# A change to a kernel

A Trainium2 kernel in raw Bass. Each change is traced through the code before it is run; then its result is given, and at the end why.

## The inputs

From the reference program:

~~~python
kernel_name = 'mk_dlrm_tower_d1_rec_r8_c971e3'
~~~

The reference program's inputs, by name, type and shape:

~~~text
dense_ctx: float32 [512, 16]
ids: int32 [512, 32]
tbl_0: float32 [12500, 32]
tbl_1: float32 [1000, 32]
tbl_2: float32 [1000, 32]
tbl_3: float32 [12500, 32]
tbl_4: float32 [125000, 32]
tbl_5: float32 [125000, 32]
tbl_6: float32 [125000, 32]
tbl_7: float32 [12500, 32]
tbl_8: float32 [1250, 32]
tbl_9: float32 [12500, 32]
tbl_10: float32 [12500, 32]
tbl_11: float32 [125000, 32]
tbl_12: float32 [125000, 32]
tbl_13: float32 [1250, 32]
tbl_14: float32 [12500, 32]
tbl_15: float32 [125000, 32]
tbl_16: float32 [12500, 32]
tbl_17: float32 [1250, 32]
tbl_18: float32 [1250, 32]
tbl_19: float32 [125000, 32]
tbl_20: float32 [1250, 32]
tbl_21: float32 [1250, 32]
tbl_22: float32 [1000, 32]
tbl_23: float32 [1250, 32]
tbl_24: float32 [1250, 32]
tbl_25: float32 [1250, 32]
tbl_26: float32 [1250, 32]
tbl_27: float32 [1000, 32]
tbl_28: float32 [1000, 32]
tbl_29: float32 [1000, 32]
tbl_30: float32 [1000, 32]
tbl_31: float32 [1000, 32]
W_top1: float32 [272, 512]
b_top1: float32 [512]
W_top2: float32 [512, 256]
b_top2: float32 [256]
W_top3: float32 [256, 1]
L0_rec_filter_0: float32 [1, 1024, 128]
L0_rec_filter_1: float32 [1, 4096, 128]
~~~

## The kernel

This version passes the check below. Lines that stand in the diff are not repeated here, as marked.

~~~python
from contextlib import ExitStack
import concourse.bass as bass
from concourse import mybir
F32 = mybir.dt.float32
F32R = mybir.dt.float32r
I32 = mybir.dt.int32
U32 = mybir.dt.uint32
ALU = mybir.AluOpType
ACT = mybir.ActivationFunctionType
AX = mybir.AxisListType
P = 128
FIELDS = 32
DIM = 32
MAPS = 128
GROUPS = 4
PER_GROUP = DIM // GROUPS
HALF = PER_GROUP // 2
COLS = HALF * P
HQ, HI = 8, 4
MQ, MJ = 16, 8
SHIFTS = 16
ST = 4
NJ = 3
CJ = MJ - NJ
# ... lines 25 to 33 stand in the diff
    B = ids.shape[0]
    TILES = B // P
    STRIPS = TILES * 2 * GROUPS
    CTX = dense_t.shape[0]
    N1, N2 = w_top1.shape[1], w_top2.shape[1]
    M1, M2 = N1 // P, N2 // P
    x_rows = nc.dram_tensor("x_rows", [STRIPS, 2 * FIELDS, COLS], F32).ap()
    cur0_rows = nc.dram_tensor("cur0_rows", [2, MAPS, COLS], F32).ap()
    with ExitStack() as ctx:
        def sb(name, shape, dt=F32):
            return ctx.enter_context(nc.sbuf_tensor(name, shape, dt))
        def psum(name, shape):
            return ctx.enter_context(nc.psum_tensor(name, shape, F32))
        def sem(name):
            return ctx.enter_context(nc.semaphore(name))
        ids_sb = sb("ids_sb", [P, TILES, FIELDS], I32)
        emb = sb("emb", [P, TILES * FIELDS * DIM])
        ident = sb("ident", [P, P])
        xt = sb("xt", [P, 2, COLS])
        w0 = sb("w0", [P, ST, MAPS])
        w0_far = sb("w0_far", [3 * FIELDS, MAPS], F32R)
        w1_sb = sb("w1_sb", [P, HI, NJ, MAPS])
        w1_hi = sb("w1_hi", [P, HI, CJ, MAPS], F32R)
        w1_lo = sb("w1_lo", [P, HI, CJ, MAPS], F32R)
        x_shift = sb("x_shift", [P, ST, COLS])
        x_four = sb("x_four", [P, COLS])
# ... lines 60 to 75 stand in the diff
        w0a, w0b = z[:, 0, :, 0:MAPS], z[:, 1, :, 0:MAPS]
        w0_far_raw = z[0:3 * FIELDS, 0, 0, MAPS:2 * MAPS]
        w1_raw = z_whole[:].rearrange("p r i c -> p (r i c)")[:, 0:HI * CJ * MAPS].rearrange(
            "p (i j n) -> p i j n", i=HI, n=MAPS)
        h1, h2, y_sb = z[:, 0, 0:M1, 0:B], z[:, 1, 0:M2, 0:B], z_whole[0:1, 0, 0, 0:B]
        pooled = emb[:, 0:2 * B].rearrange("p (l b) -> p l b", l=2)
        wt1 = emb[:, 2 * B:2 * B + 2 * N1].rearrange("p (k n) -> p k n", k=2)
# ... lines 83 to 89 stand in the diff
        ps_top = ps_rep
        ids_in = sem("ids_in")
        ident_in = sem("ident_in")
        w0_in = sem("w0_in")
        w1_in = sem("w1_in")
        w1_raw_in = sem("w1_raw_in")
        top_in = sem("top_in")
        gathered = [sem(f"gathered{t}") for t in range(TILES)]
        w_high = sem("w_high")
        w_ready = sem("w_ready")
        x_turned = sem("x_turned")
        x_copied = sem("x_copied")
        x_stored = [sem(f"x_stored{s}") for s in range(2)]
        shift_in = sem("shift_in")
        rep_in = [sem(f"rep_in{s}") for s in range(2)]
        cur0_rep_in = [sem(f"cur0_rep_in{s}") for s in range(2)]
        z_ready = sem("z_ready")
# ... lines 107 to 126 stand in the diff
        y_stored = sem("y_stored")
# ... lines 128 to 156 stand in the diff
            return z_index(STRIPS if isinstance(a, int) and a == STRIPS else 1, k) % RING
        block = ctx.enter_context(nc.Block())
        @block.gpsimd
        def _(pool):
            def gather(t):
                tile = emb[:, t * FIELDS * DIM:(t + 1) * FIELDS * DIM].rearrange("p (f d) -> p f d", d=DIM)
                for f in range(FIELDS):
                    nc.gpsimd.indirect_dma_start(
                        out=tile[:, f, :], out_offset=None, in_=tables[f],
# ... lines 166 to 226 stand in the diff
                s = half_tile % 2
                sp.wait_ge(x_copied, half_tile + 1)
                strips = x_rows[half_tile * GROUPS:(half_tile + 1) * GROUPS]
# ... lines 230 to 235 stand in the diff
                sp.wait_ge(cur0_stored, (a + 1) * DMA)
                rows = cur0_rows[s].rearrange("(q j) c -> q (j c)", j=MJ)
                sp.dma_start(
# ... lines 239 to 244 stand in the diff
                for a, src, step_h, step_s in ((w0a, w0_wide, 2 * FIELDS + 1, 1),
                                               (w0b, w0_tall, FIELDS + 1, FIELDS)):
                    sp.dma_start(
                        a[sq * FIELDS:(sq + 1) * FIELDS],
                        bass.AP(src.tensor, ST * sq * step_s * MAPS,
                                [[step_h * MAPS, FIELDS], [step_s * MAPS, ST], [1, MAPS]]),
                    ).then_inc(w0_in, DMA)
            sp.dma_start(w0_far_raw, bass.AP(w0_wide.tensor, SHIFTS * MAPS,
                                             [[0, 3], [(2 * FIELDS + 1) * MAPS, FIELDS], [1, MAPS]]),
                         ).then_inc(w0_in, DMA)
            w1_v = w1.rearrange("o (hq i mq jm) n -> (o hq) mq i (jm n)", hq=HQ, i=HI, mq=MQ)
            for hq in range(HQ):
                rows = slice(hq * MQ, (hq + 1) * MQ)
                sp.dma_start(w1_raw[rows].rearrange("p i j n -> p i (j n)"),
                             w1_v[hq, :, :, NJ * MAPS:]).then_inc(w1_raw_in, DMA)
# ... lines 260 to 271 stand in the diff
            sp.dma_start(wt1_ctx, w_top1[2 * P:2 * P + CTX]).then_inc(top_in, DMA)
            sp.dma_start(wt2, w_top2.rearrange("(k p) n -> p k n", p=P)).then_inc(top_in, DMA)
            with nc.allow_non_contiguous_dma(reason="a few hundred bias and column words"):
                sp.dma_start(wt3[:], w_top3.rearrange("(k p) o -> p (k o)", p=P)).then_inc(top_in, DMA)
# ... lines 276 to 284 stand in the diff
        @block.scalar
        def _(act):
            def copy_x(t):
                for s in range(2):
# ... lines 289 to 390 stand in the diff
                nc.scalar.activation(h1[:, m, :], ps_top[:, m % 2, 0:B], ACT.Relu,
                                     bias=bt1[:, m:m + 1]).then_inc(top_act, 1)
            for m in range(M2):
                act.wait_ge(top_sum, M1 + m + 1)
                nc.scalar.activation(h2[:, m, :], ps_top[:, m % 2, 0:B], ACT.Relu,
                                     bias=bt2[:, m:m + 1]).then_inc(top_act, 1)
            act.wait_ge(top_sum, M1 + M2 + 1)
            nc.scalar.copy(y_sb, ps_top[0:1, 0, 0:B]).then_inc(top_act, 1)
        @block.vector
# ... lines 400 to 454 stand in the diff
            nc.vector.tensor_tensor(w0[:], w0a, w0b, ALU.add).then_inc(w_ready, 1)
            dve.wait_ge(w_high, 1)
            low = slice(FIELDS, 2 * FIELDS)
            nc.vector.tensor_tensor(w0_far[low], w0_far_raw[low], w0_far[low],
                                    ALU.subtract).then_inc(w_ready, 1)
            dve.wait_ge(w_high, 2)
# ... lines 461 to 473 stand in the diff
                pe.wait_ge(gathered[t], FIELDS * DMA)
# ... lines 475 to 484 stand in the diff
                early = a if isinstance(a, int) else STRIPS
# ... lines 486 to 511 stand in the diff
                    last.then_inc(halves_used if halved else z_used, 1)
            def step(a, s):
                layer1(a, s)
                layer2(a - 1, 1 - s)
            pe.wait_ge(ident_in, DMA)
            turn_x(0)
            pe.wait_ge(w_ready, 4)
            layer1(0, 0)
            pe.wait_ge(w1_in, HQ * DMA)
            for a in range(1, TURN_STEP + TILES):
                if a > TURN_STEP:
                    turn_x(a - TURN_STEP)
                step(a, a % 2)
            with pe.Fori(3, STRIPS // 2 - 1) as k:
                step(2 * k + 1, 1)
                step(2 * k + 2, 0)
            step(STRIPS - 1, 1)
            layer2(STRIPS - 1, 1)
            pe.wait_ge(top_in, TOP_DMAS * DMA)
            pe.wait_ge(folded, 4 * TILES)
            for m in range(M1):
                cols = slice(m * P, (m + 1) * P)
                if m >= 2:
                    pe.wait_ge(top_act, m - 1)
                bank = ps_top[:, m % 2, 0:B]
                nc.tensor.matmul(bank, wt1[:, 0, cols], pooled[:, 0, :], start=True, stop=False)
                nc.tensor.matmul(bank, wt1[:, 1, cols], pooled[:, 1, :], start=False, stop=False)
                nc.tensor.matmul(bank, wt1_ctx[:, cols], ctx_sb, start=False, stop=True).then_inc(top_sum, 1)
            for m in range(M2):
                pe.wait_ge(top_act, M1)
                for k in range(M1):
                    last = nc.tensor.matmul(ps_top[:, m % 2, 0:B], wt2[:, k, m * P:(m + 1) * P], h1[:, k, :],
                                            start=(k == 0), stop=(k == M1 - 1))
                last.then_inc(top_sum, 1)
            pe.wait_ge(top_act, M1 + M2)
            for k in range(M2):
                last = nc.tensor.matmul(ps_top[0:1, 0, 0:B], wt3[:, k:k + 1], h2[:, k, :],
                                        start=(k == 0), stop=(k == M2 - 1))
            last.then_inc(top_sum, 1)
def kernel(**inputs):
    import numpy as np
    import concourse.bacc as bacc
    from concourse.bass_utils import run_bass_kernel_spmd
    nc = bacc.Bacc("TRN2", target_bir_lowering=False, num_devices=1)
    arrays = {}
    def dram_in(name, a):
        a = np.ascontiguousarray(a)
        arrays[name] = a
        return nc.dram_tensor(name, a.shape, mybir.dt.from_np(a.dtype), kind="ExternalInput").ap()
    filter_0 = np.asarray(inputs["L0_rec_filter_0"]).reshape(FIELDS, FIELDS, MAPS)
    dense_t = dram_in("dense_t", np.asarray(inputs["dense_ctx"]).T)
    ids = dram_in("ids_in", inputs["ids"])
    tables = [dram_in(f"tbl_{f}", inputs[f"tbl_{f}"]) for f in range(FIELDS)]
    top = [dram_in(n, inputs[n]) for n in ("W_top1", "b_top1", "W_top2", "b_top2", "W_top3")]
    w0_wide = dram_in("w0_wide", np.concatenate([filter_0, filter_0], axis=1))
    w0_tall = dram_in("w0_tall", np.concatenate([filter_0, filter_0], axis=0))
    w1 = dram_in("w1", inputs["L0_rec_filter_1"])
    identity = dram_in("identity", np.eye(P, dtype=np.float32))
    out = nc.dram_tensor("y", (inputs["ids"].shape[0], 1), F32, kind="ExternalOutput").ap()
    build_cin_tower(nc, dense_t, ids, tables, *top, w0_wide, w0_tall, w1, identity, out)
    r = run_bass_kernel_spmd(nc, [arrays], core_ids=[0])
    return r.results[0]["y"]
~~~

## The check

Each version is built for the chip and then run in the instruction-level simulator with its race detector on. The run must end, and the outputs must be finite and agree with the reference within bounds. A version can fail by a data race, a semaphore race, a deadlock, NaN or inf, wrong values, a read of memory that it has not written, or a refusal by the build. The simulator fills memory that was never written with NaN and refuses most reads of bytes that still belong to an earlier tile.

## Change 1, to the kernel above

~~~diff
--- before.py
+++ after.py
@@ -25,9 +25,10 @@
 NATIVE = NJ + 1
 ORDER = [(True, 0), (False, 0), (True, 1), (False, 1), (True, 2), (False, 2), (True, 3), (True, 4)]
 RING = 2
-BANKS = 2
-POOL_HALVES = 4
-POOL_FROM = 4
+DEEP = 3
+PASSES = 1 + MJ
+BANKS = 3
+POOL_FROM = 5
 DMA = 16
 def build_cin_tower(nc: bass.Bass, dense_t, ids, tables, w_top1, b_top1, w_top2, b_top2, w_top3,
                     w0_wide, w0_tall, w1, identity, out):
@@ -60,16 +61,14 @@
         x_far = sb("x_far", [3 * FIELDS, COLS])
         x_rep = sb("x_rep", [P, 2, HI, COLS])
         cur0 = sb("cur0", [P, 2, COLS])
-        cur1 = sb("cur1", [P, 2, COLS])
         cur0_rep = sb("cur0_rep", [P, 2, MJ, COLS])
         z = sb("z", [P, RING, HI, COLS])
-        z_whole = sb("z_whole", [P, RING, HI, COLS])
-        z_hi = sb("z_hi", [P, 2, HI, COLS], F32R)
-        z_lo = sb("z_lo", [P, 2, HI, COLS], F32R)
+        z_whole = sb("z_whole", [P, DEEP, HI, COLS])
+        z_hi = sb("z_hi", [P, DEEP, HI, COLS], F32R)
+        z_lo = sb("z_lo", [P, RING, HI, COLS], F32R)
         far_whole = sb("far_whole", [3 * FIELDS, COLS])
         far = sb("far", [3 * FIELDS, COLS], F32R)
         acc = sb("acc", [P, 2, COLS])
-        zero = sb("zero", [P, 1])
         wt3 = sb("wt3", [P, M2])
         bt1 = sb("bt1", [P, M1])
         bt2 = sb("bt2", [P, M2])
@@ -83,7 +82,7 @@
         wt2 = emb[:, 2 * B + 2 * N1:2 * B + 2 * N1 + M1 * N2].rearrange("p (k n) -> p k n", k=M1)
         at = 2 * B + 2 * N1 + M1 * N2
         wt1_ctx, ctx_sb = emb[0:CTX, at:at + N1], emb[0:CTX, at + N1:at + N1 + B]
-        ps_x = psum("ps_x", [P, 2, COLS])
+        ps_x = psum("ps_x", [P, COLS])
         ps0 = psum("ps0", [P, 2, COLS])
         ps1 = psum("ps1", [P, 2, COLS])
         ps_rep = psum("ps_rep", [P, BANKS, COLS])
@@ -107,20 +106,19 @@
         z_used = sem("z_used")
         whole_ready = sem("whole_ready")
         hi_ready = sem("hi_ready")
-        rep_ready = sem("rep_ready")
+        passed = sem("passed")
         lo_ready = sem("lo_ready")
         pool_lo_ready = sem("pool_lo_ready")
         halves_used = sem("halves_used")
         far_whole_ready = sem("far_whole_ready")
         far_hi_ready = sem("far_hi_ready")
         far_ready = sem("far_ready")
+        pool_far_ready = sem("pool_far_ready")
         l0_done = sem("l0_done")
         cur0_ready = sem("cur0_ready")
         cur0_stored = sem("cur0_stored")
-        cur1_ready = sem("cur1_ready")
         acc0_done = sem("acc0_done")
         acc1_done = sem("acc1_done")
-        zeroed = sem("zeroed")
         folded = sem("folded")
         top_sum = sem("top_sum")
         top_act = sem("top_act")
@@ -128,29 +126,49 @@
         W0_DMAS = 2 * SHIFTS // ST + 1
         TOP_DMAS = 7
         SHIFT_DMAS = 3
+        TAKE_PLACE = 3
         TURN_STEP = 3
-        assert NATIVE % RING == 0 and MJ % BANKS == 0
-        def halved_slot(s, k):
+        assert NATIVE % RING == 0 and PASSES % BANKS == 0
+        def is_number(a, below):
+            return isinstance(a, int) and a < below
+        def lo_slot(s, k):
             return (CJ * s + k) % RING
-        def by_pool(c, k):
-            return k < POOL_HALVES and not (isinstance(c, int) and c < POOL_FROM)
+        def last_in(c, k, buffers):
+            if k >= buffers:
+                return c, k - buffers
+            return c - 1, max(x for x in range(CJ) if x % buffers == k)
         def wait_halved(eng, c, k):
-            if by_pool(c, k):
-                eng.wait_ge(pool_lo_ready, POOL_HALVES * (c - POOL_FROM) + k + 1)
-            elif isinstance(c, int) and c < POOL_FROM:
+            if is_number(c + 1, POOL_FROM):
                 eng.wait_ge(lo_ready, CJ * c + k + 1)
             else:
-                eng.wait_ge(lo_ready, CJ * POOL_FROM + (CJ - POOL_HALVES) * (c - POOL_FROM) + k - POOL_HALVES + 1)
+                eng.wait_ge(pool_lo_ready, CJ * (c + 1 - POOL_FROM) + k + 1)
         def wait_product(eng, c, p):
             halved, k = ORDER[p]
             if halved:
                 eng.wait_ge(whole_ready, CJ * c + k + 1)
             else:
                 eng.wait_ge(z_ready, z_index(c + 1, k + 1) + 1)
+        def wait_taken(eng, a, place):
+            if place == 0:
+                eng.wait_ge(far_whole_ready, a + 1)
+            else:
+                wait_product(eng, a - 1, place - 1)
+        def pass_index(a, place):
+            if isinstance(a, int) and a == 0:
+                return 0
+            return PASSES * (a - 1) + 1 + place - (1 if isinstance(a, int) and a == STRIPS else 0)
+        def pass_bank(a, place):
+            return pass_index(a if isinstance(a, int) and a in (0, STRIPS) else 1, place) % BANKS
         def low_half(eng, c, sc, k, done):
-            slot = halved_slot(sc, k)
             eng.wait_ge(hi_ready, CJ * c + k + 1)
-            eng.tensor_tensor(z_lo[:, slot], z_whole[:, slot], z_hi[:, slot], ALU.subtract).then_inc(done, 1)
+            if not (isinstance(c, int) and CJ * c + k < RING):
+                eng.wait_ge(halves_used, CJ * c + k - RING + 1)
+            eng.tensor_tensor(z_lo[:, lo_slot(sc, k)], z_whole[:, k % DEEP], z_hi[:, k % DEEP],
+                              ALU.subtract).then_inc(done, 1)
+        def far_low_half(eng, a, done):
+            eng.wait_ge(far_hi_ready, a + 1)
+            low = slice(2 * FIELDS, 3 * FIELDS)
+            eng.tensor_tensor(far[low], far_whole[low], far[low], ALU.subtract).then_inc(done, 1)
         def z_index(a, k):
             return NATIVE * (a - 1) + 1 + k - (1 if isinstance(a, int) and a == STRIPS else 0)
         def z_slot(a, k):
@@ -166,61 +184,19 @@
                         in_offset=bass.IndirectOffsetOnAxis(
                             ap=ids_sb[:, t, f:f + 1].bitcast(U32), axis=0),
                     ).then_inc(gathered[t], DMA)
-            def add(layer, a, r):
-                cur, ready, done = ((cur0, cur0_ready, acc0_done), (cur1, cur1_ready, acc1_done))[layer]
-                pool.wait_ge(ready, a + 1)
-                if r == 0:
-                    nc.gpsimd.tensor_tensor(acc[:, layer, :], cur[:, 0, :], zero[:].to_broadcast([P, COLS]),
-                                            ALU.add).then_inc(done, 1)
-                else:
-                    pool.wait_ge(done, a)
-                    nc.gpsimd.tensor_tensor(acc[:, layer, :], acc[:, layer, :], cur[:, r % 2, :],
-                                            ALU.add).then_inc(done, 1)
-            def fold(layer, t):
-                done = (acc0_done, acc1_done)[layer]
-                pool.wait_ge(done, 2 * GROUPS * (t + 1))
-                nc.gpsimd.tensor_tensor(acc[:, layer, 0:2 * P], acc[:, layer, 0:2 * P],
-                                        acc[:, layer, 2 * P:4 * P], ALU.add).then_inc(folded, 1)
-                pool.wait_ge(folded, 4 * t + 2 * layer + 1)
-                nc.gpsimd.tensor_tensor(pooled[:, layer, bass.ds(t * P, P)], acc[:, layer, 0:P],
-                                        acc[:, layer, P:2 * P], ALU.add).then_inc(folded, 1)
-                pool.wait_ge(folded, 4 * t + 2 * layer + 2)
-            nc.gpsimd.memset(zero[:], 0.0).then_inc(zeroed, 1)
-            def low_halves(c, sc, ks):
-                for k in ks:
-                    low_half(nc.gpsimd, c, sc, k, pool_lo_ready)
-            def step(a, s, r, t=0):
-                low_halves(a - 1, 1 - s, range(1))
-                add(1, a - 2, (r - 2) % (2 * GROUPS))
-                if r < 2:
-                    fold(r, t - 1)
-                low_halves(a - 1, 1 - s, range(1, 2))
-                add(0, a, r)
-                low_halves(a - 1, 1 - s, range(2, POOL_HALVES))
+            def step(a, s):
+                far_low_half(nc.gpsimd, a, pool_far_ready)
+                for k in range(CJ):
+                    low_half(nc.gpsimd, a - 1, 1 - s, k, pool_lo_ready)
             pool.wait_ge(ids_in, DMA)
-            gather(0)
-            gather(1)
-            pool.wait_ge(zeroed, 1)
-            add(0, 0, 0)
-            add(0, 1, 1)
-            gather(2)
-            gather(3)
-            for a in range(2, 2 * GROUPS):
-                if a > POOL_FROM:
-                    step(a, a % 2, a)
-                else:
-                    add(1, a - 2, a - 2)
-                    add(0, a, a)
-            pool.wait_ge(x_turned, 2 * TILES)
-            with pool.Fori(1, TILES) as t:
-                for r in range(2 * GROUPS):
-                    step(2 * GROUPS * t + r, r % 2, r, t)
-            low_halves(STRIPS - 1, 1, range(1))
-            add(1, STRIPS - 2, 2 * GROUPS - 2)
-            fold(0, TILES - 1)
-            low_halves(STRIPS - 1, 1, range(1, POOL_HALVES))
-            add(1, STRIPS - 1, 2 * GROUPS - 1)
-            fold(1, TILES - 1)
+            for t in range(TILES):
+                gather(t)
+            step(POOL_FROM, POOL_FROM % 2)
+            with pool.Fori((POOL_FROM + 1) // 2, STRIPS // 2) as k:
+                step(2 * k, 0)
+                step(2 * k + 1, 1)
+            for k in range(CJ):
+                low_half(nc.gpsimd, STRIPS - 1, 1, k, pool_lo_ready)
         @block.sync
         def _(sp):
             def store_x(half_tile):
@@ -230,6 +206,31 @@
                 for twice in range(2):
                     sp.dma_start(strips[:, twice * FIELDS:(twice + 1) * FIELDS, :].rearrange("g f c -> f g c"),
                                  xt[:, s, :]).then_inc(x_stored[s], DMA)
+            def wait_x(a):
+                if isinstance(a, int) and a < 2 * GROUPS:
+                    sp.wait_ge(x_stored[a // GROUPS], 2 * DMA)
+                else:
+                    for s in range(2):
+                        sp.wait_ge(x_stored[s], TILES * 2 * DMA)
+            def load_shift(a):
+                wait_x(a)
+                first = x_rows[bass.ds(a, 1), 0:1, :].rearrange("o f c -> (o f) c")
+                sp.dma_start(x_shift[:].rearrange("p t c -> p (t c)"),
+                             bass.AP(first.tensor, first.offset,
+                                     [[ST * COLS, SHIFTS // ST], [COLS, FIELDS], [1, ST * COLS]]),
+                             ).then_inc(shift_in, DMA)
+                sp.dma_start(x_four[:], bass.AP(first.tensor, first.offset,
+                                                [[0, SHIFTS // ST], [COLS, FIELDS], [1, COLS]]),
+                             ).then_inc(shift_in, DMA)
+                sp.dma_start(x_far[:], bass.AP(first.tensor, first.offset + SHIFTS * COLS,
+                                               [[0, 3], [COLS, FIELDS], [1, COLS]]),
+                             ).then_inc(shift_in, DMA)
+            def load_rep(a, s):
+                wait_x(a)
+                first = x_rows[bass.ds(a, 1), 0:1, :].rearrange("o f c -> (o f) c")
+                sp.dma_start(x_rep[:, s].rearrange("p i c -> p (i c)"),
+                             bass.AP(first.tensor, first.offset,
+                                     [[HI * COLS, HQ], [0, MQ], [1, HI * COLS]])).then_inc(rep_in[s], DMA)
             def copy_cur0(a, s):
                 sp.wait_ge(cur0_ready, a + 1)
                 sp.dma_start(cur0_rows[s], cur0[:, s, :]).then_inc(cur0_stored, DMA)
@@ -239,6 +240,14 @@
                     cur0_rep[:, s].rearrange("p j c -> p (j c)"),
                     rows.unsqueeze(0).to_broadcast([HQ, MQ, MJ * COLS]),
                 ).then_inc(cur0_rep_in[s], DMA)
+            def step(a, s):
+                if not (isinstance(a, int) and a == STRIPS - 1):
+                    sp.wait_ge(far_whole_ready, a + 1)
+                    load_shift(a + 1)
+                if not is_number(a, 2):
+                    wait_product(sp, a - 2, MJ - 1)
+                load_rep(a, s)
+                copy_cur0(a, s)
             sp.dma_start(ids_sb[:], ids.rearrange("(t p) f -> p t f", p=P)).then_inc(ids_in, DMA)
             sp.dma_start(ident[:], identity).then_inc(ident_in, DMA)
             for sq in range(SHIFTS // ST):
@@ -260,12 +269,13 @@
                 sp.dma_start(w1_sb[rows].rearrange("p i j n -> p i (j n)"),
                              w1_v[hq, :, :, 0:NJ * MAPS]).then_inc(w1_in, DMA)
             store_x(0)
+            load_shift(0)
             store_x(1)
             for a in range(TURN_STEP + TILES):
                 if a > TURN_STEP:
                     store_x(2 * (a - TURN_STEP))
                     store_x(2 * (a - TURN_STEP) + 1)
-                copy_cur0(a, a % 2)
+                step(a, a % 2)
             sp.wait_ge(x_turned, 2 * TILES)
             sp.dma_start(ctx_sb, dense_t).then_inc(top_in, DMA)
             sp.dma_start(wt1, w_top1[0:2 * P].rearrange("(k p) n -> p k n", p=P)).then_inc(top_in, DMA)
@@ -276,9 +286,9 @@
                 sp.dma_start(bt1[:], b_top1.rearrange("(k p) -> p k", p=P)).then_inc(top_in, DMA)
                 sp.dma_start(bt2[:], b_top2.rearrange("(k p) -> p k", p=P)).then_inc(top_in, DMA)
             with sp.Fori(3, STRIPS // 2 - 1) as k:
-                copy_cur0(2 * k + 1, 1)
-                copy_cur0(2 * k + 2, 0)
-            copy_cur0(STRIPS - 1, 1)
+                step(2 * k + 1, 1)
+                step(2 * k + 2, 0)
+            step(STRIPS - 1, 1)
             sp.wait_ge(top_act, M1 + M2 + 1)
             sp.dma_start(out.rearrange("b o -> o b"), y_sb).then_inc(y_stored, DMA)
             sp.wait_ge(y_stored, DMA)
@@ -289,102 +299,81 @@
                     act.wait_ge(x_turned, 2 * t + s + 1)
                     if t > 0:
                         act.wait_ge(x_stored[s], t * 2 * DMA)
-                    nc.scalar.copy(xt[:, s, :], ps_x[:, s, :]).then_inc(x_copied, 1)
-            def load_shift(a):
-                first = x_rows[bass.ds(a, 1), 0:1, :].rearrange("o f c -> (o f) c")
-                act.dma_start(x_shift[:].rearrange("p t c -> p (t c)"),
-                              bass.AP(first.tensor, first.offset,
-                                      [[ST * COLS, SHIFTS // ST], [COLS, FIELDS], [1, ST * COLS]]),
-                              ).then_inc(shift_in, DMA)
-                act.dma_start(x_four[:], bass.AP(first.tensor, first.offset,
-                                                 [[0, SHIFTS // ST], [COLS, FIELDS], [1, COLS]]),
-                              ).then_inc(shift_in, DMA)
-                act.dma_start(x_far[:], bass.AP(first.tensor, first.offset + SHIFTS * COLS,
-                                                [[0, 3], [COLS, FIELDS], [1, COLS]]),
-                              ).then_inc(shift_in, DMA)
-            def load_rep(a, s):
-                first = x_rows[bass.ds(a, 1), 0:1, :].rearrange("o f c -> (o f) c")
-                act.dma_start(x_rep[:, s].rearrange("p i c -> p (i c)"),
-                              bass.AP(first.tensor, first.offset,
-                                      [[HI * COLS, HQ], [0, MQ], [1, HI * COLS]])).then_inc(rep_in[s], DMA)
-            def high_half(c, sc, k):
-                g, slot = CJ * c + k, halved_slot(sc, k)
-                act.wait_ge(whole_ready, g + 1)
-                if not isinstance(g, int) or g >= RING:
-                    act.wait_ge(halves_used, g - RING + 1)
-                nc.scalar.copy(z_hi[:, slot], z_whole[:, slot]).then_inc(hi_ready, 1)
-            def pass_rep(c, sc, turn, p):
-                if p == 0:
-                    act.wait_ge(cur0_rep_in[sc], (turn + 1) * DMA)
-                if p >= BANKS:
-                    wait_product(act, c, p - BANKS)
-                elif not isinstance(c, int) or c > 0:
-                    wait_product(act, c - 1, p - BANKS + MJ)
-                halved, k = ORDER[p]
-                j = NJ + k if halved else k
-                nc.scalar.copy(ps_rep[:, p % BANKS, :], cur0_rep[:, sc, j, :]).then_inc(rep_ready, 1)
-            def take_cur1(c, s):
-                act.wait_ge(halves_used, CJ * (c + 1))
-                if not isinstance(c, int) or c >= 2:
-                    act.wait_ge(acc1_done, c - 1)
-                nc.scalar.activation(cur1[:, s, :], ps1[:, s, :], ACT.Relu).then_inc(cur1_ready, 1)
+                    nc.scalar.copy(xt[:, s, :], ps_x[:]).then_inc(x_copied, 1)
+            def pass_factor(a, s, turn, place):
+                bank = pass_bank(a, place)
+                if not (isinstance(a, int) and pass_index(a, place) < BANKS):
+                    back = place - BANKS
+                    if isinstance(a, int) and a in (1, STRIPS):
+                        full = [(x, y) for x in (a - 1, a) for y in range(PASSES)
+                                if not (x == 0 and y > 0) and not (x == STRIPS and y == 0)]
+                        wait_taken(act, *full[full.index((a, place)) - BANKS])
+                    elif back >= 0:
+                        wait_taken(act, a, back)
+                    else:
+                        wait_taken(act, a - 1, back + PASSES)
+                if place == 0:
+                    act.wait_ge(shift_in, (a + 1) * SHIFT_DMAS * DMA)
+                    factor = x_four[:]
+                else:
+                    sc, turn_c = 1 - s, turn if s == 1 else turn - 1
+                    if place == 1:
+                        act.wait_ge(cur0_rep_in[sc], (turn_c + 1) * DMA)
+                    halved, k = ORDER[place - 1]
+                    factor = cur0_rep[:, sc, NJ + k if halved else k, :]
+                nc.scalar.copy(ps_rep[:, bank, :], factor).then_inc(passed, 1)
+            def high_half(c, k):
+                act.wait_ge(whole_ready, CJ * c + k + 1)
+                before, kb = last_in(c, k, DEEP)
+                if not (isinstance(before, int) and before < 0):
+                    act.wait_ge(halves_used, CJ * before + kb + 1)
+                nc.scalar.copy(z_hi[:, k % DEEP], z_whole[:, k % DEEP]).then_inc(hi_ready, 1)
             def take_cur0(a, s):
                 act.wait_ge(l0_done, a + 1)
-                if not isinstance(a, int) or a >= 2:
+                if not is_number(a, 2):
                     act.wait_ge(cur0_stored, (a - 1) * DMA)
-                    act.wait_ge(acc0_done, a - 1)
                 nc.scalar.activation(cur0[:, s, :], ps0[:, s, :], ACT.Relu).then_inc(cur0_ready, 1)
             def step(a, s, turn):
-                early = a if isinstance(a, int) else TURN_STEP + TILES
-                c, sc, turn_c = a - 1, 1 - s, turn if s == 1 else turn - 1
-                if early < STRIPS:
-                    act.wait_ge(far_whole_ready, a + 1)
-                    if early < STRIPS - 1:
-                        load_shift(a + 1)
-                    if early > 0:
+                last = isinstance(a, int) and a == STRIPS
+                for place in range(1 if last else 0, PASSES):
+                    if place == 0:
+                        act.wait_ge(far_whole_ready, a + 1)
                         act.wait_ge(l0_done, a)
-                    nc.scalar.copy(far[:], far_whole[:]).then_inc(far_hi_ready, 1)
-                    if early >= 2:
-                        wait_product(act, a - 2, MJ - 1)
-                    load_rep(a, s)
-                if early == 0:
-                    take_cur0(a, s)
-                    for p in range(BANKS):
-                        pass_rep(a, s, turn, p)
-                else:
-                    for p in range(MJ):
-                        if p + BANKS < MJ:
-                            pass_rep(c, sc, turn_c, p + BANKS)
-                        elif early < STRIPS:
-                            pass_rep(a, s, turn, p + BANKS - MJ)
-                        halved, k = ORDER[p]
+                        nc.scalar.copy(far[:], far_whole[:]).then_inc(far_hi_ready, 1)
+                    else:
+                        halved, k = ORDER[place - 1]
                         if halved:
-                            high_half(c, sc, k)
-                        if p == 0 and early >= 2:
-                            take_cur1(a - 2, s)
-                        if p == 2 and early < STRIPS:
-                            take_cur0(a, s)
+                            high_half(a - 1, k)
+                    if place + BANKS < PASSES:
+                        pass_factor(a, s, turn, place + BANKS)
+                    elif isinstance(a, int) and a == STRIPS - 1:
+                        pass_factor(a + 1, 1 - s, turn + s, place + BANKS - PASSES + 1) \
+                            if place + BANKS - PASSES + 1 < BANKS + 1 else None
+                    elif not last:
+                        pass_factor(a + 1, 1 - s, turn + s, place + BANKS - PASSES)
+                    if place == TAKE_PLACE and not last:
+                        take_cur0(a, s)
             act.wait_ge(w0_in, W0_DMAS * DMA)
             nc.scalar.copy(w0_far[:], w0_far_raw).then_inc(w_high, 1)
             act.wait_ge(w1_raw_in, HQ * DMA)
             nc.scalar.copy(w1_hi[:], w1_raw).then_inc(w_high, 1)
             copy_x(0)
-            act.wait_ge(x_stored[0], 2 * DMA)
-            load_shift(0)
-            for a in range(TURN_STEP + TILES):
+            pass_factor(0, 0, 0, 0)
+            act.wait_ge(far_whole_ready, 1)
+            nc.scalar.copy(far[:], far_whole[:]).then_inc(far_hi_ready, 1)
+            pass_factor(1, 1, 0, 0)
+            take_cur0(0, 0)
+            for place in range(1, BANKS):
+                pass_factor(1, 1, 0, place)
+            for a in range(1, TURN_STEP + TILES):
                 if a > TURN_STEP:
                     copy_x(a - TURN_STEP)
-                if a == TURN_STEP:
-                    act.wait_ge(x_stored[1], 2 * DMA)
                 step(a, a % 2, a // 2)
-            for s in range(2):
-                act.wait_ge(x_stored[s], TILES * 2 * DMA)
             with act.Fori(3, STRIPS // 2 - 1) as k:
                 step(2 * k + 1, 1, k)
                 step(2 * k + 2, 0, k + 1)
             step(STRIPS - 1, 1, STRIPS // 2 - 1)
             step(STRIPS, 0, STRIPS // 2)
-            take_cur1(STRIPS - 1, 1)
             act.wait_ge(top_in, TOP_DMAS * DMA)
             for m in range(M1):
                 act.wait_ge(top_sum, m + 1)
@@ -400,55 +389,84 @@
         def _(dve):
             def layer1_products(a, first=False):
                 dve.wait_ge(shift_in, (a + 1) * SHIFT_DMAS * DMA)
+                dve.wait_ge(passed, pass_index(a, 0) + 1)
+                four = ps_rep[:, pass_bank(a, 0)]
                 slot = 0 if first else z_slot(a, 0)
                 if not first and not (isinstance(a, int) and z_index(a, 0) < RING):
                     dve.wait_ge(z_used, z_index(a, 0) - RING + 1)
                 nc.vector.tensor_tensor(
-                    z[:, slot], x_shift[:], x_four[:].unsqueeze(1).to_broadcast([P, ST, COLS]),
+                    z[:, slot], x_shift[:], four.unsqueeze(1).to_broadcast([P, ST, COLS]),
                     ALU.mult).then_inc(z_ready, 1)
                 if not first:
-                    dve.wait_ge(far_ready, a)
-                nc.vector.tensor_tensor(far_whole[:], x_four[0:3 * FIELDS], x_far[:],
+                    if is_number(a - 1, POOL_FROM):
+                        dve.wait_ge(far_ready, a)
+                    else:
+                        dve.wait_ge(pool_far_ready, a - POOL_FROM)
+                nc.vector.tensor_tensor(far_whole[:], x_far[:], four[0:3 * FIELDS],
                                         ALU.mult).then_inc(far_whole_ready, 1)
-            def far_low_half(a):
-                dve.wait_ge(far_hi_ready, a + 1)
-                low = slice(2 * FIELDS, 3 * FIELDS)
-                nc.vector.tensor_tensor(far[low], far_whole[low], far[low], ALU.subtract).then_inc(far_ready, 1)
-            def product(into, c, sc, p, j):
-                dve.wait_ge(rep_ready, MJ * c + p + 1)
+            def product(into, a, s, p, j):
+                dve.wait_ge(passed, pass_index(a, p + 1) + 1)
                 return nc.vector.tensor_tensor(
-                    into, x_rep[:, sc], ps_rep[:, p % BANKS].unsqueeze(1).to_broadcast([P, HI, COLS]), ALU.mult)
-            def step(a, s, turn, last=False):
-                early = a if isinstance(a, int) else STRIPS
+                    into, x_rep[:, 1 - s],
+                    ps_rep[:, pass_bank(a, p + 1)].unsqueeze(1).to_broadcast([P, HI, COLS]), ALU.mult)
+            def add(layer, a, r):
+                done = (acc0_done, acc1_done)[layer]
+                if layer == 0:
+                    dve.wait_ge(cur0_ready, a + 1)
+                else:
+                    dve.wait_ge(halves_used, CJ * (a + 1))
+                bank = (ps0, ps1)[layer][:, r % 2, :]
+                if r == 0:
+                    nc.vector.tensor_scalar(acc[:, layer, :], bank, 0.0, None, ALU.max).then_inc(done, 1)
+                else:
+                    dve.wait_ge(done, a)
+                    nc.vector.scalar_tensor_tensor(out=acc[:, layer, :], in0=bank, scalar=0.0,
+                                                   in1=acc[:, layer, :], op0=ALU.max,
+                                                   op1=ALU.add).then_inc(done, 1)
+            def fold(layer, t):
+                done = (acc0_done, acc1_done)[layer]
+                dve.wait_ge(done, 2 * GROUPS * (t + 1))
+                nc.vector.tensor_tensor(acc[:, layer, 0:2 * P], acc[:, layer, 0:2 * P],
+                                        acc[:, layer, 2 * P:4 * P], ALU.add).then_inc(folded, 1)
+                dve.wait_ge(folded, 4 * t + 2 * layer + 1)
+                nc.vector.tensor_tensor(pooled[:, layer, bass.ds(t * P, P)], acc[:, layer, 0:P],
+                                        acc[:, layer, P:2 * P], ALU.add).then_inc(folded, 1)
+                dve.wait_ge(folded, 4 * t + 2 * layer + 2)
+            def step(a, r, turn, t):
+                s = r % 2
+                last = isinstance(a, int) and a == STRIPS
                 if not last:
                     layer1_products(a)
                 c, sc = a - 1, 1 - s
                 owed = None
-                if early >= 2:
-                    owed = (a - 2, s, CJ - 1)
-                turn_c = turn if s == 1 else turn - 1
-                dve.wait_ge(rep_in[sc], (turn_c + 1) * DMA)
+                dve.wait_ge(rep_in[sc], ((turn if s == 1 else turn - 1) + 1) * DMA)
                 for p, (halved, k) in enumerate(ORDER):
+                    if p == 3:
+                        if not is_number(a, 2):
+                            add(1, a - 2, (r - 2) % (2 * GROUPS))
+                        if r < 2 and not is_number(a, 2):
+                            fold(r, t - 1)
                     if not halved:
                         idx = z_index(a, k + 1)
                         if not isinstance(a, int) or idx >= RING:
                             dve.wait_ge(z_used, idx - RING + 1)
-                        product(z[:, z_slot(a, k + 1)], c, sc, p, k).then_inc(z_ready, 1)
+                        product(z[:, z_slot(a, k + 1)], a, s, p, k).then_inc(z_ready, 1)
+                    else:
+                        before, kb = last_in(c, k, DEEP)
+                        if not (isinstance(before, int) and before < 0):
+                            wait_halved(dve, before, kb)
+                        product(z_whole[:, k % DEEP], a, s, p, NJ + k).then_inc(whole_ready, 1)
                     if owed is not None:
-                        low_half(nc.vector, *owed, lo_ready)
+                        low_half(nc.vector, c, sc, owed, lo_ready)
                         owed = None
-                    if halved:
-                        if k >= RING:
-                            wait_halved(dve, c, k - RING)
-                        elif early >= 2:
-                            wait_halved(dve, c - 1, k - RING + CJ)
-                        product(z_whole[:, halved_slot(sc, k)], c, sc, p, NJ + k).then_inc(whole_ready, 1)
-                        if not by_pool(c, k) and k < CJ - 1:
-                            owed = (c, sc, k)
-                    if p == 1 and not last:
-                        far_low_half(a)
-                if last:
-                    low_half(nc.vector, c, sc, CJ - 1, lo_ready)
+                    if halved and is_number(a, POOL_FROM):
+                        owed = k
+                    if p == 1 and is_number(a, POOL_FROM):
+                        far_low_half(nc.vector, a, far_ready)
+                    if p == 4 and not last:
+                        add(0, a, r)
+                if owed is not None:
+                    low_half(nc.vector, c, sc, owed, lo_ready)
             dve.wait_ge(w0_in, W0_DMAS * DMA)
             nc.vector.memset(w0b[0:FIELDS, 0, :], 0.0).then_inc(w_ready, 1)
             dve.wait_ge(w_ready, 1)
@@ -461,13 +479,17 @@
             nc.vector.tensor_tensor(w1_lo[:], w1_raw, w1_hi[:], ALU.subtract).then_inc(w_ready, 1)
             dve.wait_ge(w_ready, 4)
             layer1_products(0, first=True)
-            far_low_half(0)
-            for a in range(1, POOL_FROM + 2):
-                step(a, a % 2, a // 2)
-            with dve.Fori(POOL_FROM // 2 + 1, STRIPS // 2) as k:
-                step(2 * k, 0, k)
-                step(2 * k + 1, 1, k)
-            step(STRIPS, 0, STRIPS // 2, last=True)
+            far_low_half(nc.vector, 0, far_ready)
+            add(0, 0, 0)
+            for a in range(1, 2 * GROUPS):
+                step(a, a, a // 2, 0)
+            dve.wait_ge(x_turned, 2 * TILES)
+            with dve.Fori(1, TILES) as t:
+                for r in range(2 * GROUPS):
+                    step(2 * GROUPS * t + r, r, GROUPS * t + r // 2, t)
+            step(STRIPS, 0, STRIPS // 2, TILES)
+            add(1, STRIPS - 1, 2 * GROUPS - 1)
+            fold(1, TILES - 1)
         @block.tensor
         def _(pe):
             def turn_x(t):
@@ -475,10 +497,10 @@
                 src = emb[:, t * FIELDS * DIM:(t + 1) * FIELDS * DIM].rearrange(
                     "p (fg e) -> p e fg", e=PER_GROUP)
                 for half in range(2):
-                    if t > 0:
-                        pe.wait_ge(x_copied, 2 * t + half - 1)
+                    if 2 * t + half > 0:
+                        pe.wait_ge(x_copied, 2 * t + half)
                     for e in range(HALF):
-                        last = nc.tensor.transpose(ps_x[:, half, e * P:(e + 1) * P],
+                        last = nc.tensor.transpose(ps_x[:, e * P:(e + 1) * P],
                                                    src[:, half * HALF + e], ident[:])
                     last.then_inc(x_turned, 1)
             def layer1(a, s):
@@ -486,26 +508,29 @@
                 slot = 0 if early == 0 else z_slot(a, 0)
                 pe.wait_ge(z_ready, z_index(a, 0) + 1 if early else 1)
                 if early >= 2:
-                    pe.wait_ge(cur0_ready, a - 1)
+                    pe.wait_ge(acc0_done, a - 1)
                 for t in range(ST):
                     last = nc.tensor.matmul(ps0[:, s, :], w0[:, t, :], z[:, slot, t, :], start=(t == 0),
                                             stop=False)
                 last.then_inc(z_used, 1)
-                pe.wait_ge(far_ready, a + 1)
+                if is_number(a, POOL_FROM):
+                    pe.wait_ge(far_ready, a + 1)
+                else:
+                    pe.wait_ge(pool_far_ready, a + 1 - POOL_FROM)
                 nc.tensor.matmul(ps0[:, s, :], w0_far[:], far[:], start=False,
                                  stop=True).then_inc(l0_done, 1)
             def layer2(c, s):
                 if not isinstance(c, int) or c >= 2:
-                    pe.wait_ge(cur1_ready, c - 1)
+                    pe.wait_ge(acc1_done, c - 1)
                 for p, (halved, k) in enumerate(ORDER):
                     if not halved:
                         pe.wait_ge(z_ready, z_index(c + 1, k + 1) + 1)
                         runs = [(w1_sb[:, i, k, :], z[:, z_slot(c + 1, k + 1), i, :]) for i in range(HI)]
                     else:
                         wait_halved(pe, c, k)
-                        slot = halved_slot(s, k)
-                        runs = [(w[:, i, k, :], half[:, slot, i, :]) for i in range(HI)
-                                for w, half in ((w1_lo, z_hi), (w1_hi, z_hi), (w1_hi, z_lo))]
+                        hi, lo = z_hi[:, k % DEEP], z_lo[:, lo_slot(s, k)]
+                        runs = [(w[:, i, k, :], half[:, i, :]) for i in range(HI)
+                                for w, half in ((w1_lo, hi), (w1_hi, hi), (w1_hi, lo))]
                     for n, (weights, moving) in enumerate(runs):
                         last = nc.tensor.matmul(ps1[:, s, :], weights, moving, start=(p == 0 and n == 0),
                                                 stop=(p == MJ - 1 and n == len(runs) - 1))
~~~

### Trace

1. Hunks in diff order.
- Constants: DEEP 3, PASSES 9, BANKS 3, POOL_FROM 5.
- Buffers: `cur1` and `zero` go; `z_whole` and `z_hi` get three slots, `z_lo` two. `ps_x` becomes one bank and `ps_rep` three.
- Semaphores: `passed` replaces `rep_ready`; `pool_far_ready` is new; `cur1_ready` and `zeroed` go.
- Helpers: `last_in`, `wait_taken`, `pass_index`, `pass_bank`, `low_half`, `far_low_half`.
- Pool: gathers, then all low halves from strip 5; the adds and folds leave it.
- SP: takes over `load_shift` and `load_rep`.
- ACT: passes `x_four` and `cur0_rep` into PSUM, makes high halves and takes cur0.
- DVE: products, adds from PSUM, folds.
- PE: single-bank transpose; its waits move to `acc0_done` and `acc1_done`.

2. Sizes. The loops join at 7 = TURN_STEP + TILES, so TILES = 4, B = 512, STRIPS = 32. PSUM: 1+2+2+3 = 8 banks, exactly full. SBUF bytes per partition:
- emb 16384, ids 512, ident 512, xt 4096, w0 2048, w0_far 512
- w1_sb 6144, w1_hi and w1_lo 20480
- x_shift 8192, x_four and x_far 4096, x_rep 16384
- cur0 4096, cur0_rep 32768
- z 16384, z_whole 24576, z_hi 24576, z_lo 16384
- far_whole and far 4096, acc 4096.

The sum is 206336, plus small biases. About 208 KiB = 212992 is usable, so roughly 6.4 KiB remains.

3. Pass numbering. Strip 0 has index 0; strip 1 has 1..9; strip 31 has 271..279. Strip 32 subtracts one, so place 1 is 280 and place 8 is 287. Banks are `(1+place)%3` in the middle; strip 32 place 1 gives 280%3 = 1. This equals the global index modulo 3 because PASSES is 9.

4. Can a pass overwrite an unread bank? Index 3 is (1,2), and `full` gives (0,0), so it waits for far_whole_ready 1. That follows both DVE reads of `four`. (2,0), index 10, waits for (1,6), index 7. (32,1), index 280, waits for (31,6), index 277. ACT at strip 31 places 6,7,8 emits places 1,2,3 of strip 32, and step 32 emits 4..8. Every bank has its take before its rewrite.

5. x buffers. `load_shift(a+1)` waits `far_whole_ready, a + 1`. That product follows the ACT copy of x_four through `passed`, is the last DVE reader of x_far, and comes after the product that is the last DVE reader of x_shift. `load_rep(a)` waits for the last product of strip a-2, the previous reader of that x_rep slot. DVE waits on rep_in by turn: a=7 uses slot 0 and turn 3, so 64 = four loads (0,2,4,6). Correct.

6. Could `wait_x` be met by a later store's increments? At a=4, store_x(3) has been issued on x_stored[1]. It needs x_copied 4, and ACT makes that copy only after `x_stored[s]` reached 32. The first 32 therefore precede any later increment. From a=8 loads wait for the full 128, issued by a=6.

7. cur0 chain. Passes of strip a-1 all precede `take_cur0(a)` in ACT's strict FIFO (the Trainium skill's PSUM page). SP rewrites cur0_rep only after cur0_ready a+1. The passed slot is `1-s`. At strip 32, turn 16 gives turn_c 15, hence 256 on slot 1: sixteen loads, correct. cur0 itself is rewritten after cur0_stored (a-1)*16.

8. Three deep slots. k=0,1,2,3,4 use 0,1,2,0,1. `last_in` gives k=0→(c-1,3), k=1→(c-1,4), k=2→(c-1,2), k=3→(c,0), k=4→(c,1). z_hi waits on halves_used for these, z_whole on the low half. z_lo uses (5s+k)%2, matching global g%2, and waits for g-2 used. Are two consumers of z_whole covered? The low half waits hi_ready, so the high copy has also read it.

9. DVE-to-Pool handover. DVE makes lows for a<=4, c<=3: 20 increments. Pool starts at a=5, c=4, and `5*(c+1-5)+k+1` starts at 1. DVE at a=5, k=0 waits (3,3): lo_ready 19, made in step 4. Far lows: DVE makes strips 0..4; a=6 waits pool_far_ready 1, made by Pool step 5. Pool's loop covers 6..31, then c=31 is finished separately. Counts agree.

10. Deadlock at start: ACT passes index 0, DVE multiplies, far_whole_ready 1. SP loads strip 1, ACT passes index 1, PE finishes l0, cur0 is taken, SP replicates it, ACT passes place 1. At a=1, low k=2 on DVE waits halves_used 1: PE needs low k=0, emitted at p=1, and far low, also at p=1. Both are earlier. `add(0,1)` at p=4 waits take_cur0(1), which ACT reaches after whole k=1, from p=2. No cycle.

11. Steady deadlock, a=8. DVE layer1 needs z_used 28, PE layer2(6) through p=3, which needs Pool lows k=0,1 of c=6 from Pool step 7. ACT place 0 then needs l0_done 8, and Pool far low 8 follows. PE layer1(8) continues and layer2(7) needs Pool lows after it. ACT's stall for cur0_rep_in comes at place 7, when strip 8's passes are all out. Progress holds. At a=4..6 SP's store waits for copy_x, which needs strip a-1 work, the gathers of its tile and SP's earlier stores.

12. PSUM readers. `add(0,a)` reads ps0 after cur0_ready a+1, hence after ACT's read; PE rewrites after acc0_done a-1. `add(1,a-2)` waits halves_used 5(a-1), the final matmul group of that strip. ps_x: each half waits x_copied 2t+half, so transposes and copies alternate. Does an add use two PSUM inputs? No: the bank is in0 and acc is in SBUF. Products likewise have one PSUM input. Pool operands are all SBUF.

13. Accumulation. r=0 overwrites acc with max(bank,0); others add. At a=8t, fold(0,t-1) at p=3 precedes add(0,8t) at p=4. At a=8t+1, add(1,8t-1) precedes fold(1,t-1). folded ends at 16, which PE awaits. pooled overlays emb, and DVE waits x_turned 8 before the loop. The tail step 32 adds strip 30, folds layer 0, then adds 31 and folds layer 1.

14. Overlays: w1_raw spans z_whole slots 0 and 1, read before w_ready 4. ps_top is written after folded 16, beyond all products. y_sb is written last.

15. Forecast: no fault is found. The riskiest new access is the single ring of three PSUM banks shared by x_four and cur0 factors; `wait_taken(act, a - 1, back + PASSES)` and its edge list close it. The residual risk is the nearly full SBUF and an unprinted interaction. The version should pass.

Verdict before the run: it passes the check (chance of passing: 85 in 100).

### Result

The version failed with a data race.

~~~text
RaceCondition: Serialization hazard (Pool instruction with Q7 core 4 reading SBUF partitions 64-79 then Pool instruction with Q7 core 0 reading SBUF partitions 64-79): the earlier instruction completes at semaphore $109 >= 512 and engine Pool has only waited for $109 >= 0 when the current instruction issues; two Q7 cores both reading, or both writing, the same 16 SBUF partitions at the same time can corrupt data and hang the Pool engine (seen on trn2 hardware). Make the Pool engine wait for the earlier instruction's completion before it issues the current one.
Earlier instruction:
I-436 :  PL DMACopy out=[dt.float32@emb_set+4064:[[4096, 128], [1, 32]]] in=[dt.float32@tbl_31_set:[[32, 1000], [1, 32]], dt.uint32@ids_sb_set+127:[[128, 128], [1, 1]], R[Pool_last_index_434]] queue=qPoolDynamic mode=Copy oob_is_err=True cce_op=AluOpType.bypass single_packet=False ant_dge_precooked=False  update:S[gathered3]+=16
Current instruction:
I-438 :  PL TensorTensor wait:S[far_hi_ready]>=6 out=[dt.float32r@far_set+32768:[[512, 32], [1, 512]]] in=[dt.float32@far_whole_set+32768:[[512, 32], [1, 512]], dt.float32r@far_set+32768:[[512, 32], [1, 512]]] op=AluOpType.subtract  update:S[pool_far_ready]++1
~~~

## Trying a fix

The message pairs I-436, the last gather into `emb`, whose Q7 core 4 reads partitions 64-79, with I-438, the first Pool `far_low_half`. Its operands start at partition 64, `slice(2 * FIELDS, 3 * FIELDS)`, so core 0 reads 64-79. Pool waited only for `far_hi_ready` 6, never for `gathered3` 512 = 32 * 16. The line `far_low_half(nc.gpsimd, a, pool_far_ready)` set this off. The same slip recurs in every step: the far half uses cores 0 and 1 on 64-95, while the full-height `low_half` uses cores 4 and 5 there, before and after it. A repair can supply three waits or explicit drains: all gathers done before step 5, the previous five lows done before a far half, and that far half done before the next lows. Waits keep the work on Pool; moving it back would undo the change.

~~~diff
--- before.py
+++ after.py
@@ -186,5 +186,8 @@
                     ).then_inc(gathered[t], DMA)
             def step(a, s):
+                if not is_number(a, POOL_FROM + 1):
+                    pool.wait_ge(pool_lo_ready, CJ * (a - POOL_FROM))
                 far_low_half(nc.gpsimd, a, pool_far_ready)
+                pool.wait_ge(pool_far_ready, a - POOL_FROM + 1)
                 for k in range(CJ):
                     low_half(nc.gpsimd, a - 1, 1 - s, k, pool_lo_ready)
@@ -192,4 +195,6 @@
             for t in range(TILES):
                 gather(t)
+            for t in range(TILES):
+                pool.wait_ge(gathered[t], FIELDS * DMA)
             step(POOL_FROM, POOL_FROM % 2)
             with pool.Fori((POOL_FROM + 1) // 2, STRIPS // 2) as k:
~~~

Before far half a, Pool has issued 5 * (a - 5) lows, and after it a - 4 far halves, so both counts are exact and name only earlier Pool work. The gathers depend only on `ids_in`. No wait points forward, so no cycle arises, and no buffer grows. The lows after the loop follow the last far wait. The remaining risk is a second fault in later strips that the first one hid, since the run stopped at Pool's first subtraction. Chance of passing: 87 in 100.

The patched version passed the check.

The run confirms that with these waits the reported race is gone and no second fault shows; the patched version was not run on a chip. The patch cures the fault and gives up overlap between Pool's far and low halves. No run tested either hunk alone. "Pool waited only for `far_hi_ready` 6" is false, since `pool.wait_ge(ids_in, DMA)` comes first. "In every step" overstates: step 5 has no lows before its far half.

## Why change 1 failed

The rule that decides the case is the message's: two Q7 cores must not both read, or both write, the same 16 partitions at once. The Trainium skill's GPSIMD Engine Reference adds that consecutive Pool instructions are no barrier between cores. Before the change, DVE made the far half and Pool's printed compute started at partition 0, where each core serves the same rows as in a gather. By the message, a chip can be harmed: corruption and a hung Pool engine were seen on trn2. The failing version on a chip is not run.

The trace in hindsight. Step 9's counts hold, but it checked only counts: "Far lows: DVE makes strips 0..4; a=6 waits pool_far_ready 1, made by Pool step 5." It stopped once the semaphores added up, and did not look at the instruction in front of the far half on Pool. Step 12's "Pool operands are all SBUF" tested memory but not start partitions. Step 15's "The version should pass" is the false conclusion.

The diff showed `gather(t)` directly before `step(POOL_FROM, POOL_FROM % 2)`. Nor does other work imply the missing order: PE awaits the last gather only in `turn_x(3)`, at a = 6, so strip 5 can reach Pool earlier. Inside `step`, the waits of `low_half` are `hi_ready` and `halves_used`, and for k = 0 and 1 neither tells Pool that its own far half has completed. From k = 2 on, `halves_used` counts a matmul that PE issues only after it has awaited that far half.

To carry over. When an instruction moves onto Pool, compare its core-to-partition map, counted from its start partition, with that of each Pool instruction that may still be running beside it, gathers included. Where two different cores would both read, or both write, the same 16 partitions, look for a wait on Pool that implies the earlier one's completion.
